# A change to a kernel

A Trainium2 kernel in raw Bass. Each change is traced through the code before it is run; then its result is given, and at the end why.

## The inputs

The reference program's inputs, by name, type and shape:

~~~text
L0_attn_x: float32 [2, 1024, 512]
L0_attn_wq: float32 [512, 4096]
L0_attn_wk: float32 [512, 1024]
L0_attn_wv: float32 [512, 1024]
L0_attn_wo: float32 [4096, 512]
L0_ffn_w12: float32 [1024, 512]
L0_ffn_b12: float32 [1024]
L0_ffn_w3: float32 [512, 512]
L0_ffn_b3: float32 [512]
L0_c: float32 [2, 512]
L0_wmod: float32 [512, 3072]
~~~

## The kernel

This version passes the check below. Parts that the changes do not touch are left out, as marked.

~~~python
from contextlib import ExitStack
import concourse.bass as bass
from concourse import mybir
P = 128
F32 = mybir.dt.float32
F32R = mybir.dt.float32r
U8 = mybir.dt.uint8
ALU = mybir.AluOpType
ACT = mybir.ActivationFunctionType
AX = mybir.AxisListType
EPS = 1e-5
MIN_GATE = 0.25
LOWEST = -3.4028234663852886e38
class Frame:
    def __init__(self, eng, s, regs=None, least=None):
        self.eng, self.s, self.regs, self.least, self.turn = eng, s, regs, least, 0
        if regs is not None:
            for per, reg in regs["base"].items():
                eng.reg_mul(reg, s, per)
    def wait(self, sem, per, k):
        if self.regs is None:
            if per * self.s + k > 0:
                self.eng.wait_ge(sem, per * self.s + k)
            return
        assert per * self.least + k > 0, (per, k)
        reg = self.regs["tmp"][self.turn % len(self.regs["tmp"])]
        self.turn += 1
        self.eng.reg_add(reg, self.regs["base"][per], k)
        self.eng.wait_ge(sem, reg)
    def stand(self):
        if self.regs is not None:
            self.eng.nop(nofuse=True)
def loop_registers(eng, name, pers):
    return {"base": {per: eng.alloc_register(f"{name}_x{per}") for per in pers},
            "tmp": [eng.alloc_register(f"{name}_t{i}") for i in range(8)]}
def adaln_block(nc, x, wq, wk, wv, wo, w12, b12, w3, b3, cond, wmod, cos, sin, x1_spill, out):
    B, SEQ, D = x.shape
    DH = cos.shape[0]
    NKV = wk.shape[1] // DH
    G = wq.shape[1] // DH // NKV
    M = w3.shape[0]
    KT = D // P
    NT = SEQ // P
    CH = 4
    CT = CH * P
    SCALE = float(DH) ** -0.5
    assert (B, NT, KT, G, DH, M, D) == (2, 8, 4, 4, 128, 512, 512)
    STEPS = B * NKV
    with ExitStack() as ctx:
        def sb(name, shape, dt):
            return ctx.enter_context(nc.sbuf_tensor(name, shape, dt))
        def sem(name):
            return ctx.enter_context(nc.semaphore(name))
        base = {}
        def sbr(name, shape, dt):
            base[name] = nc.sbuf_base
            return sb(name, shape, dt)
        def over(name, region, offset, shape, dt):
            return nc.alloc_sbuf_tensor_at(name, shape, dt, offset=base[region] + offset)
        hT = sb("hT", [P, 2, KT, SEQ], F32R)
        wp = sb("wp", [P, 2, 6, 512], F32R)
        wos = sb("wos", [P, 2, G, D], F32R)
        qT = [sbr(f"qT{i}", [P, 2, G, CT], F32R) for i in range(2)]
        kv = sb("kv", [P, 2, 2, SEQ], F32R)
        y = sbr("y", [P, NT, D], F32)
        tab = sbr("tab", [P, 2, SEQ], F32)
        bc = sb("bc", [P, 3, B, D], F32)
        st = sb("st", [P, 5, 512], F32)
        rA = sb("rA", [P, 3, 512], F32)
        rB = sb("rB", [P, 3, 512], F32)
        pr = sb("pr", [P, 2, G, P], F32)
        pT = sbr("pT", [P, 2, G, P], F32R)
        pm = sbr("pm", [P, 2, 2, G, P], F32R)
        oT = sbr("oT", [P, 2, G, P], F32R)
# ... lines 75 to 82 stand in the diff
        csil = sb("csil", [P, KT, B], F32)
        half = sb("half", [P, 1], F32)
        stat = sb("stat", [P, 2, 6], F32)
        mv = sb("mv", [P, 2, 4], F32)
        mx = sb("mx", [P, 2, G], F32)
        nb = sb("nb", [P, 2, G], F32)
        sums = sb("sums", [P, 2, G], F32)
        rs = sb("rs", [P, 2, G], F32)
# ... lines 91 to 97 left out
        x1a = over("x1a", "tab", 0, [P, CH, D], F32)
        x1b = over("x1b", "pm", 0, [P, CH, D], F32)
        pS = ctx.enter_context(nc.psum_tensor("pS", [P, 1024], F32))
        pTr, pAv, pOp, pXx, pP0, pP1 = (ctx.enter_context(nc.psum_tensor(n, [P, 512], F32))
                                        for n in ("pTr", "pAv", "pOp", "pXx", "pP0", "pP1"))
        pP = [pP0, pP1]
        s_const, s_tab, s_b3, s_c = sem("s_const"), sem("s_tab"), sem("s_b3"), sem("s_c")
# ... lines 105 to 113 stand in the diff
        r_cos, r_sin, r_sum, r_hi = sem("r_cos"), sem("r_sin"), sem("r_sum"), sem("r_hi")
        w_in = [sem(f"w_in{i}") for i in range(5)]
        w_hi, w_lo = sem("w_hi"), sem("w_lo")
        x_in = [sem(f"x_in{i}") for i in range(2)]
        l_stat, l_var, l_rstd, l_norm, l_hi = (sem(n) for n in ("l_stat", "l_var", "l_rstd", "l_norm", "l_hi"))
        s_gated, s_fin, s_zero = sem("s_gated"), sem("s_fin"), sem("s_zero")
        s_spill = [sem(f"s_spill{i}") for i in range(NT)]
        x1_in = [sem(f"x1_in{i}") for i in range(2)]
        f_pe, f_silu, f_x4, f_hi, f_lo, f_out, f_gated, f_res, f_resb = (sem(n) for n in (
            "f_pe", "f_silu", "f_x4", "f_hi", "f_lo", "f_out", "f_gated", "f_res", "f_resb"))
        s_store = [sem(f"s_store{i}") for i in range(5)]
# ... lines 125 to 130 stand in the diff
        PER_J, PER_U, PER_W, PER_R, PER_V = 12, NT, 10, 10, 2
        def jbase(b):
            return 14 + 8 * b
        def batch_of(s0):
            return s0 // NKV
        LN0, LN_TILES = 14, 8
        FFN_JOB = jbase(1) + PER_J * STEPS - 6
# ... lines 138 to 145 left out
        TURN = [8, 9, 10, 11, "K", "Q0", 12, "Q1", "Q2", 13, "Q3", "V", 14, 15]
        TURN_NOW = {4: (9, 10), 5: ("K", "Q0"), 6: ("Q1", "Q2"), 7: ("Q3", "V")}
        TURN_LATE = {3: (8,), 4: (11,), 5: (12,), 6: (13,), 7: (14, 15)}
        def turn_job(name):
            return TURN.index(name) + jbase(0) + PER_J * (NKV - 1) + 6
        def ln_job(L):
# ... lines 152 to 155 left out
            if L < 16:
                return TURN.index(L) + jbase(0) + PER_J * (NKV - 1) + 6
# ... lines 158 to 170 left out
        def ln_dst(L, part):
            if L < 16:
                return hT[:, part, :, (L % 8) * P:(L % 8 + 1) * P]
            i = L - 16
            return qT[(i // 4) % 2][:, part, :, (i % 4) * P:(i % 4 + 1) * P]
        def weight_pieces(u):
            if u == 2:
                return [(6 + h, (wos[:, 0, h], wos[:, 1, h])) for h in range(G)]
            slots = {3: (0, 1, 2), 4: (3, 4), 5: (5,)}[u]
            return [(10 + i, (wp[:, 0, i, :], wp[:, 1, i, :])) for i in slots]
        @block.tensor
        def _(pe):
            def mm3(o, hi_l, lo_l, hi_r, lo_r, start, stop):
                nc.tensor.matmul(o, hi_l, hi_r, start=start, stop=False, skip_group_check=True)
                nc.tensor.matmul(o, hi_l, lo_r, start=False, stop=False, skip_group_check=True)
                return nc.tensor.matmul(o, lo_l, hi_r, start=False, stop=stop, skip_group_check=True)
            def trans(f, u):
# ... lines 188 to 195 stand in the diff
                if b == 1 and u == 0:
# ... lines 197 to 210 stand in the diff
                f.wait(u_mask, PER_U, u + 1)
                f.wait(j_done, PER_J, jbase(b) + (6 if t >= CH else 0) + PER_J * (u // NT))
                for own in ((1, 0) if t else (0,)):
                    tt = t - own
                    v_hi, v_lo = (kv[:, i, 1, tt * P:(tt + 1) * P] for i in range(2))
                    last = mm3(pAv[:], v_hi, v_lo, pm[:, own, 0].rearrange("p h q -> p (h q)"),
                               pm[:, own, 1].rearrange("p h q -> p (h q)"), own == 1 or t == 0, own == 0)
                last.then_inc(u_av, 1)
            def out_proj(f, u):
                f.wait(u_olo, PER_U, u + 1)
                f.wait(w_lo, PER_W, 10 * (u // NT) + 10)
                f.wait(u_y, PER_U, u + 1)
                for h in range(G):
                    last = mm3(pOp[:], oT[:, 0, h], oT[:, 1, h], wos[:, 0, h], wos[:, 1, h], h == 0, h == G - 1)
                last.then_inc(u_op, 1)
            def bank_free(f, per, j, r=None):
                f.wait(j_act, per, j - 1)
                if r is None:
                    f.wait(j_done, per, j - 1)
                elif r:
                    f.wait(r_cos, PER_R, r)
            def project(f, name, ch, j, w, r=None):
                bank_free(f, PER_J, j, r)
                f.wait(w_lo, PER_W, w)
                i = SLOT[name]
                o = pP[j % 2]
                for k in range(KT):
                    last = mm3(o[:], wp[:, 0, i, k * P:(k + 1) * P], wp[:, 1, i, k * P:(k + 1) * P],
                               hT[:, 0, k, ch * CT:(ch + 1) * CT], hT[:, 1, k, ch * CT:(ch + 1) * CT],
                               k == 0, k == KT - 1)
                last.then_inc(j_pe, 1)
            def turn_rope(name):
                before = (["Q3", "V"] + TURN)[TURN.index(name)]
                if before in SLOT and before != "V":
                    return PER_R * (NKV - 1) + (10 if before in TURN[:TURN.index(name)] else 5) + SLOT[before] + 1
                return 0
            def turn_v(f, j):
                f.wait(j_act, PER_J, j + 1)
                f.wait(j_done, PER_J, j - 5)
                for t in range(CH):
                    last = nc.tensor.transpose(pXx[:, t * P:(t + 1) * P], rB[:, j % 3, t * P:(t + 1) * P], ident[:])
                last.then_inc(v_turn, 1)
            def ln_transpose(L):
                j = ln_job(L)
                r = 0
                if L == 4:
                    r = SLOT["Q3"] + 1
# ... lines 258 to 263 left out
                for k in range(KT):
                    last = nc.tensor.transpose(pP[j % 2][:, k * P:(k + 1) * P], xh[:, L % 2, k * P:(k + 1) * P],
                                               ident[:])
                last.then_inc(j_pe, 1)
            def weight_transpose(i):
                j = FFN_JOB + i
                W = 10 * STEPS + i
                bank_free(Frame(pe, 0), 0, j)
                pe.wait_ge(w_in[W % 5], 16 * (W // 5 + 1))
                for k in range(KT):
                    last = nc.tensor.transpose(pP[j % 2][:, k * P:(k + 1) * P], st[:, W % 5, k * P:(k + 1) * P],
                                               ident[:])
                last.then_inc(j_pe, 1)
# ... lines 277 to 281 left out
            def slot_jobs(f, u, b):
                js, second = u // NT, u % NT >= CH
                for name in JOBS_OF_U[u % CH]:
                    project(f, name, 0 if second else 1,
                            jbase(b) + (6 if second else 0) + PER_J * js + SLOT[name],
                            10 * (js + second) + SLOT[name] + 1,
                            PER_R * js + (10 if second else 5) + SLOT[name] - 1 if SLOT[name] >= 2 else None)
            def slot_late(f, u, b):
                js, second = u // NT, u % NT >= CH
                if u % CH == 3:
                    turn_v(f, jbase(b) + (6 if second else 0) + PER_J * js + SLOT["V"])
# ... lines 293 to 302 left out
            def mod_row(r):
# ... lines 304 to 307 left out
                for k in range(KT):
                    last = nc.tensor.matmul(row_banks[r], csil[:, k, :], wm[w][:, k, :],
                                            start=(k == 0), stop=(k == KT - 1))
                last.then_inc(s_row, 1)
            def mod_columns(kind, copied):
                for i in range(2):
                    pe.wait_ge(s_rowc, copied + i)
                    for k in range(KT):
# ... lines 316 to 322 stand in the diff
            mod_row(0)
            ln_transpose(0)
            ln_transpose(1)
            mod_row(1)
            mod_columns(0, 1)
            ln_transpose(2)
            ln_transpose(3)
            mod_row(2)
            pe.wait_ge(j_done, 4)
            f0 = Frame(pe, 0)
            for name in SLOT:
                project(f0, name, 0, 4 + SLOT[name], SLOT[name] + 1, SLOT[name] - 1 if SLOT[name] >= 2 else None)
# ... lines 335 to 352 left out
            regs = loop_registers(pe, "pe", (PER_J, PER_U, PER_W))
            for b in range(B):
                s0 = b * NKV
                f = Frame(pe, s0)
                def first_jobs(u):
                    if b == 0:
                        if u == 0:
                            pe.wait_ge(j_done, 10)
                            mod_columns(2, 3)
                        gates(u)
                    if u == 0:
                        pe.wait_ge(j_done, ln_job(8 * b + 7) + 1)
# ... lines 365 to 369 left out
                with nc.tensor.Fori(s0, s0 + NKV - 1) as s:
                    f = Frame(pe, s, regs, s0)
# ... lines 372 to 374 left out
                for u in range(2, CH):
# ... lines 376 to 380 left out
                for u in range(CH, NT):
                    def jobs():
                        if b == 0:
                            for name in TURN_NOW[u]:
# ... lines 385 to 387 left out
                                if name == "K":
                                    pe.wait_ge(j_done, ln_job(11) + 1)
                                j = turn_job(name)
                                project(Frame(pe, 0), name, 0, j, PER_W * (NKV - 1) + 10 + SLOT[name] + 1,
# ... lines 392 to 405 left out
            def ff_up(i, between=lambda: None):
                c, mp = i // 4, i % 4
                if mp == 0:
                    pe.wait_ge(j_done, ln_job(16 + 4 * c + 3) + 1)
# ... lines 410 to 412 left out
                banks = [pS[:, 0:512], pS[:, 512:1024]] if i % 2 == 0 else [pTr[:], pAv[:]]
                q = qT[c % 2]
                for part in range(2):
                    m = mp + 4 * part
                    for k in range(KT):
                        last = mm3(banks[part], hT[:, 0, k, m * P:(m + 1) * P], hT[:, 1, k, m * P:(m + 1) * P],
                                   q[:, 0, k, :], q[:, 1, k, :], k == 0, k == KT - 1)
                    if part == 0:
                        between()
                last.then_inc(f_pe, 1)
            def x4_of(c):
                return wos if c % 2 == 0 else kv[:].rearrange("p i a (m t) -> p i (a m) t", m=2)
            def ff_down(i):
# ... lines 426 to 429 left out
                o = [pOp, pXx][i % 2]
                x4 = x4_of(c)
                for m in range(4):
                    last = mm3(o[:], x4[:, 0, m, t * P:(t + 1) * P], x4[:, 1, m, t * P:(t + 1) * P],
                               wp[:, 0, m, :], wp[:, 1, m, :], m == 0, m == 3)
                last.then_inc(f_out, 1)
            fl = Frame(pe, STEPS)
# ... lines 437 to 443 stand in the diff
            def last_unit():
                out_proj(fl, -1)
                pe.wait_ge(u_y, PER_U * STEPS + 1)
            pe.wait_ge(u_plo, PER_U * STEPS)
            ff_up(1, last_unit)
            ln_transpose(20)
            ln_transpose(21)
# ... lines 451 to 462 left out
        def _(act):
            def split_weight(f, dst, W, slot):
                f.wait(w_in[slot], 32, 16 * (W // 5 + 1))
                nc.scalar.copy(dst, st[:, slot, :]).then_inc(w_hi, 1)
            def result_hi(f, u):
                f.wait(u_av, PER_U, u + 1)
                nc.scalar.copy(oT[:, 0].rearrange("p h q -> p (h q)"), pAv[:]).then_inc(u_ohi, 1)
            def p_hi(f, u):
# ... lines 471 to 488 stand in the diff
                f.wait(j_done, PER_J, j - 2)
                r = j % 3
                nc.scalar.copy(rB[0:64, r, :], pP[j % 2][64:128, :])
# ... lines 492 to 499 stand in the diff
                nc.scalar.copy(rB[:, j % 3, :], pP[j % 2][:]).then_inc(j_act, 1)
            def v_hi(f, ch, v):
                f.wait(v_turn, PER_V, v)
                nc.scalar.copy(kv[:, 0, 1, ch * CT:(ch + 1) * CT], pXx[:]).then_inc(v_half, 1)
            def jobs_act(f, u, b, js=0):
                t = u % NT
                a = t < CH
                ch = 1 if a else 0
                jb = jbase(b) + (0 if a else 6) + PER_J * js
                rb = (5 if a else 10) + PER_R * js
                def sw(n):
                    swap(f, jb + SLOT[n])
                def hi(n):
                    rope_hi(f, n, ch, jb + SLOT[n], rb + SLOT[n] + 1)
                if t % CH == 0:
                    sw("K"), sw("Q0")
                elif t % CH == 1:
                    hi("K"), hi("Q0"), sw("Q1")
                elif t % CH == 2:
                    hi("Q1"), sw("Q2"), sw("Q3")
                else:
                    hi("Q2"), hi("Q3"), v_copy(f, jb + 5), v_hi(f, ch, PER_V * js + (2 if a else 3))
            def ln_act(L):
# ... lines 523 to 526 left out
                if j >= 3:
                    act.wait_ge(j_done, j - 2)
                for k in range(KT):
                    last = nc.scalar.activation(rA[:, j % 3, k * P:(k + 1) * P], pP[j % 2][:, k * P:(k + 1) * P],
                                                ACT.Identity, bias=modT[:, kind, k, b:b + 1],
                                                scale=modT[:, kind + 1, k, b:b + 1])
                last.then_inc(j_act, 1)
# ... lines 534 to 536 left out
                nc.scalar.copy(ln_dst(L, 0), rA[:, j % 3, :].rearrange("p (k t) -> p k t", k=KT)).then_inc(l_hi, 1)
            def weight_tr_act(i):
                j = FFN_JOB + i
                act.wait_ge(j_pe, j + 1)
                dst = hT[:, 0, :, i * P:(i + 1) * P] if i < 8 else wp[:, 0, 0:4, (i - 8) * P:(i - 7) * P]
                last = nc.scalar.copy(dst, pP[j % 2][:].rearrange("p (k t) -> p k t", k=KT))
                last.then_inc(j_act, 1)
# ... lines 544 to 546 left out
                else:
                    if i == 12:
                        act.wait_ge(s_modT, 2)
                    ln_act(4 + i)
            def splits(f, u, b):
                for k, dst in weight_pieces(u):
                    if k >= 10:
# ... lines 554 to 561 stand in the diff
                if prev:
                    p_hi(f, u - 1)
                exps(f, u)
                jobs()
                if split and u in (3, 4, 5):
                    splits(f, u, b)
            act.dma_start(c8[:], cond.rearrange("b (k p) -> (b k) p", p=P)).then_inc(s_c, 16)
# ... lines 569 to 572 left out
            nc.scalar.activation(cT[:, 0].rearrange("p b k -> p (b k)"), pXx[:, 0:B * KT], ACT.Exp, scale=-1.0
                                 ).then_inc(s_cact, 1)
            def row_copy(r, slot):
                act.wait_ge(s_row, r + 1)
                nc.scalar.copy(crow[:, slot, :], row_banks[r]).then_inc(s_rowc, 1)
            def gate_copies(pair):
                for i in (2 * pair, 2 * pair + 1):
                    act.wait_ge(s_gate, i + 1)
                    nc.scalar.copy(bc[:, i // 2, i % 2, :], gate_banks[i]).then_inc(s_bc, 1)
# ... lines 582 to 590 left out
            for name in SLOT:
                j = 4 + SLOT[name]
                if name != "V":
                    swap(f0, j)
                if name not in ("K",):
                    prev_name = list(SLOT)[SLOT[name] - 1]
                    rope_hi(f0, prev_name, 0, j - 1, SLOT[prev_name] + 1)
# ... lines 598 to 606 left out
            regs = loop_registers(act, "act", (PER_J, PER_U, PER_W, PER_V, 32))
            for b in range(B):
# ... lines 609 to 616 left out
                with nc.scalar.Fori(s0, s0 + NKV - 1) as s:
                    f = Frame(act, s, regs, s0)
# ... lines 619 to 621 left out
                for u in range(2, NT):
                    def jobs():
                        if u < CH:
                            jobs_act(f, u, b)
                        elif b == 0:
# ... lines 627 to 629 left out
                            for name in TURN_NOW[u]:
                                if name in SLOT and name != "V":
# ... lines 632 to 634 left out
                            for name in TURN_NOW[u]:
                                if name in SLOT and name not in ("Q3", "V"):
                                    rope_hi(fz, name, 0, turn_job(name), r7 + SLOT[name] + 1)
# ... lines 638 to 640 left out
                    if b == 0 and u >= 3:
                        if u == 7:
                            v_hi(Frame(act, 0), 0, PER_V * (NKV - 1) + 3)
                            ln_act(14)
                            rope_hi(Frame(act, 0), "Q3", 0, turn_job("Q3"), PER_R * (NKV - 1) + 10 + SLOT["Q3"] + 1)
# ... lines 646 to 649 left out
                    if b == 1 and u >= CH:
# ... lines 651 to 653 left out
            fl = Frame(act, STEPS)
# ... lines 655 to 658 left out
            def ff_act(i):
# ... lines 660 to 663 left out
                bank = pS[:, 0:512] if i % 2 == 0 else pTr[:]
                nc.scalar.activation(pr[:, i % 2].rearrange("p h q -> p (h q)"), bank, ACT.Silu,
                                     bias=b12T[:, mp:mp + 1]).then_inc(f_silu, 1)
# ... lines 667 to 669 left out
                if c == 0 and mp == 0:
                    act.wait_ge(u_op, PER_U * STEPS)
                x4 = wos if c % 2 == 0 else kv[:].rearrange("p i a (m t) -> p i (a m) t", m=2)
                nc.scalar.copy(x4[:, 0, mp, :], rB[:, i % 3, :]).then_inc(f_hi, 1)
# ... lines 674 to 678 left out
        def _(dve):
            def result_lo(f, u):
                f.wait(u_ohi, PER_U, u + 1)
                nc.vector.tensor_tensor(oT[:, 1].rearrange("p h q -> p (h q)"), pAv[:],
                                        oT[:, 0].rearrange("p h q -> p (h q)"), ALU.subtract).then_inc(u_olo, 1)
            def p_lo(f, u):
                f.wait(u_phi, PER_U, u + 1)
# ... lines 686 to 701 stand in the diff
            def recip(f, u):
                f.wait(u_exp, PER_U, u + 1)
                nc.vector.reciprocal(rs[:, u % 2, :], sums[:, u % 2, :]).then_inc(u_rsum, 1)
            def rope_cos(f, ch, j):
                f.wait(j_act, PER_J, j + 1)
                f.wait(j_done, PER_J, j - 2)
                nc.vector.tensor_tensor(rA[:, j % 3, :], pP[j % 2][:], tab[:, 0, ch * CT:(ch + 1) * CT],
                                        ALU.mult).then_inc(r_cos, 1)
            def rope_sum(f, j, r):
                f.wait(r_sin, PER_R, r)
                f.wait(r_cos, PER_R, r)
                nc.vector.tensor_tensor(rA[:, j % 3, :], rA[:, j % 3, :], rB[:, j % 3, :], ALU.add
# ... lines 714 to 722 stand in the diff
                                        kv[:, 0, 1, ch * CT:(ch + 1) * CT], ALU.subtract).then_inc(j_done, 1)
            def add_y(f, u, b):
                t = u % NT
                f.wait(u_op, PER_U, u + 1)
                dve.wait_ge(s_zero, 1 + (NT if b else 0))
                nc.vector.tensor_tensor(y[:, t, :], y[:, t, :], pOp[:], ALU.add).then_inc(u_y, 1)
            def jobs_dve(f, u, b, mid, js=0):
                t = u % NT
                a = t < CH
                ch = 1 if a else 0
                jb = jbase(b) + (0 if a else 6) + PER_J * js
                rb = (5 if a else 10) + PER_R * js
                def cos_(n):
                    rope_cos(f, ch, jb + SLOT[n])
                def sum_(n):
                    rope_sum(f, jb + SLOT[n], rb + SLOT[n] + 1)
                def lo(n):
                    rope_lo(f, n, ch, jb + SLOT[n], rb + SLOT[n] + 1)
                if t % CH == 0:
                    mid(), cos_("K"), cos_("Q0")
                elif t % CH == 1:
                    sum_("K"), sum_("Q0"), mid(), lo("K"), lo("Q0"), cos_("Q1")
                elif t % CH == 2:
                    sum_("Q1"), mid(), lo("Q1"), cos_("Q2"), cos_("Q3")
                else:
                    sum_("Q2"), sum_("Q3"), mid(), lo("Q2"), lo("Q3")
            def late_dve(f, u, js=0):
                if u % CH == 3:
                    a = u % NT < CH
                    v_lo(f, 1 if a else 0, PER_V * js + (2 if a else 3))
# ... lines 753 to 765 left out
            def ln_apply(L):
# ... lines 767 to 769 left out
                nc.vector.tensor_scalar(xh[:, L % 2, :], ln_src(L), mv[:, L % 2, 0:1], mv[:, L % 2, 3:4],
                                        ALU.subtract, ALU.mult).then_inc(l_norm, 1)
# ... lines 772 to 774 left out
            def ln_lo(L):
                j = ln_job(L)
                if L < 4:
                    dve.wait_ge(j_act, j + 1)
                    nc.vector.tensor_copy(ln_dst(L, 0), rA[:, j % 3, :].rearrange("p (k t) -> p k t", k=KT)
                                          ).then_inc(l_hi, 1)
                dve.wait_ge(l_hi, L + 1)
                nc.vector.tensor_tensor(ln_dst(L, 1), rA[:, j % 3, :].rearrange("p (k t) -> p k t", k=KT),
                                        ln_dst(L, 0), ALU.subtract).then_inc(j_done, 1)
            def weight_tr_lo(i):
                j = FFN_JOB + i
                dve.wait_ge(j_act, j + 1)
                dst, hi = ((hT[:, a, :, i * P:(i + 1) * P] if i < 8 else wp[:, a, 0:4, (i - 8) * P:(i - 7) * P])
                           for a in (1, 0))
                nc.vector.tensor_tensor(dst, pP[j % 2][:].rearrange("p (k t) -> p k t", k=KT), hi, ALU.subtract
                                        ).then_inc(j_done, 1)
# ... lines 791 to 795 left out
            def split_weight(f, dst, W, slot):
                f.wait(w_hi, PER_W, W + 1)
                nc.vector.tensor_tensor(dst[1], st[:, slot, :], dst[0], ALU.subtract).then_inc(w_lo, 1)
            def splits(f, u):
                for k, dst in weight_pieces(u):
                    split_weight(f, dst, k, k % 5)
# ... lines 802 to 814 left out
                    add_y(f, u - 2, b2)
                late()
            dve.wait_ge(s_cact, 1)
            nc.vector.tensor_scalar(cT[:, 0], cT[:, 0], 1.0, None, ALU.add).then_inc(s_cdve, 1)
            dve.wait_ge(s_cdve, 1)
            nc.vector.reciprocal(cT[:, 1], cT[:, 0]).then_inc(s_cdve, 1)
            dve.wait_ge(s_cdve, 2)
# ... lines 822 to 828 stand in the diff
            def mod_out(kind):
                nc.vector.tensor_copy(modT[:, kind], pXx[:, 8 * kind:8 * kind + 8].rearrange(
                    "p (k b) -> p k b", k=KT))
                return nc.vector.tensor_scalar(modT[:, kind + 1], pXx[:, 8 * kind + 8:8 * kind + 16].rearrange(
                    "p (k b) -> p k b", k=KT), 1.0, None, ALU.add)
            dve.wait_ge(s_mod, 1)
            mod_out(0).then_inc(s_modT, 1)
# ... lines 836 to 840 left out
            def gate_row(gate):
                bank, g = row_banks[2 + gate], grow[:, gate, :]
                dve.wait_ge(s_row, gate + 3)
                nc.vector.tensor_scalar(g, bank, 0.0, 0.5, ALU.is_ge, ALU.subtract).then_inc(s_gdve, 1)
# ... lines 845 to 852 left out
            names = list(SLOT)
# ... lines 854 to 856 left out
                    rope_lo(f0, names[i - 1], 0, 3 + i, i)
                rope_sum(f0, 4 + i, i + 1)
                if i in (2, 3):
                    ln_apply(2 + i)
                if i in (1, 2):
                    ln_stats(3 + i)
            rope_lo(f0, "Q3", 0, 8, 5)
# ... lines 864 to 870 stand in the diff
                def first_jobs(u, mid):
                    if (b, u) == (0, 0):
                        dve.wait_ge(s_mod, 2)
                        mod_out(2).then_inc(s_modT, 1)
                    jobs_dve(f, u, b, mid)
                for u in range(2):
                    unit_step(f, u, b, lambda mid: first_jobs(u, mid), prev=s0 > 0 or u > 0, prev2=s0 > 0)
# ... lines 878 to 883 left out
                with nc.vector.Fori(s0, s0 + NKV - 1) as s:
                    f = Frame(dve, s, regs, s0)
# ... lines 886 to 889 left out
                for u in range(2, NT):
                    def jobs(mid):
                        if u < CH:
# ... lines 893 to 897 left out
                        elif b == 0:
                            fz, r7 = Frame(dve, 0), PER_R * (NKV - 1) + 10
                            names = [n for n in TURN_NOW[u] if n in SLOT and n != "V"]
# ... lines 901 to 911 left out
                            for name in names:
                                rope_sum(fz, turn_job(name), r7 + SLOT[name] + 1)
                            for name in names:
                                rope_lo(fz, name, 0, turn_job(name), r7 + SLOT[name] + 1)
# ... lines 916 to 925 left out
                    def late():
                        if u < CH:
# ... lines 928 to 934 left out
                        elif b == 0:
                            if u == 7:
                                v_lo(Frame(dve, 0), 0, PER_V * (NKV - 1) + 3)
# ... lines 938 to 950 left out
            fl = Frame(dve, STEPS)
# ... lines 952 to 957 left out
            def ff_x4(i):
# ... lines 959 to 963 left out
                bank = pS[:, 512:1024] if i % 2 == 0 else pAv[:]
                nc.vector.scalar_tensor_tensor(out=rB[:, i % 3, :], in0=bank, scalar=b12T[:, 4 + mp:5 + mp],
                                               in1=pr[:, i % 2].rearrange("p h q -> p (h q)"), op0=ALU.add,
                                               op1=ALU.mult).then_inc(f_x4, 1)
            def ff_lo(i):
                c, mp = i // 4, i % 4
                dve.wait_ge(f_hi, i + 1)
                x4 = wos if c % 2 == 0 else kv[:].rearrange("p i a (m t) -> p i (a m) t", m=2)
                nc.vector.tensor_tensor(x4[:, 1, mp, :], rB[:, i % 3, :], x4[:, 0, mp, :], ALU.subtract
# ... lines 973 to 995 left out
        def _(pool):
            def mask(f, u):
                f.wait(u_plo, PER_U, u + 1)
                f.wait(u_av, PER_U, u)
                f.stand()
                for own in ((0, 1) if u % NT else (0,)):
                    for part in range(2):
                        sign, op = (1, ALU.is_ge) if own == 0 else (-1, ALU.is_gt)
                        last = nc.gpsimd.affine_select(out=pm[:, own, part], in_=pT[:, part], compare_op=op,
                                                       fill=0.0, base=0, pattern=[[0, G], [sign, P]],
                                                       channel_multiplier=-sign)
                last.then_inc(u_mask, 1)
            def normalise(f, u):
                f.wait(u_rsum, PER_U, u + 1)
                nc.gpsimd.tensor_tensor(pr[:, u % 2], pr[:, u % 2],
                                        rs[:, u % 2, :].unsqueeze(2).to_broadcast([P, G, P]), ALU.mult
                                        ).then_inc(u_norm, 1)
            def rope_sin(f, ch, j):
                f.wait(j_act, PER_J, j + 1)
                nc.gpsimd.tensor_tensor(rB[:, j % 3, :], rB[:, j % 3, :], tab[:, 1, ch * CT:(ch + 1) * CT],
                                        ALU.mult).then_inc(r_sin, 1)
            def jobs_pool(f, u, b, js=0):
                t = u % NT
                jb = jbase(b) + (0 if t < CH else 6) + PER_J * js
                for name in JOBS_OF_U[t % CH]:
                    if name != "V":
                        rope_sin(f, 1 if t < CH else 0, jb + SLOT[name])
# ... lines 1023 to 1031 left out
            def finish(f, u, b):
                t = u % NT
                f.wait(u_y, PER_U, u + 2)
# ... lines 1035 to 1040 left out
            def spill(t):
                pool.wait_ge(s_fin, t + 1)
                pool.dma_start(x1_spill[t * P:(t + 1) * P, :], y[:, t, :]).then_inc(s_spill[t], 16)
            def clear_y(t):
                pool.wait_ge(s_spill[t], 16)
                pool.memset(y[:, t, :], 0.0).then_inc(s_zero, 1)
            def residual_bias(i):
                pool.wait_ge(l_norm, 16 + i + 1)
# ... lines 1049 to 1063 stand in the diff
            pool.wait_ge(s_tab, 32)
            for j in range(4, 9):
                rope_sin(f0, 0, j)
                if j in (5, 6):
                    ln_rstd(j - 1)
            ln_rstd(6)
            ln_rstd(7)
            pool.wait_ge(s_row, 4)
            pool.memset(y[:, 0:NT // 2], 0.0).then_inc(u_y, 1)
            pool.memset(y[:, NT // 2:NT], 0.0).then_inc(s_zero, 1)
            regs = loop_registers(pool, "pool", (PER_J, PER_U))
            for b in range(B):
# ... lines 1076 to 1087 left out
                with nc.gpsimd.Fori(s0, s0 + NKV - 1) as s:
                    f = Frame(pool, s, regs, s0)
# ... lines 1090 to 1092 left out
                for u in range(2, NT):
                    def jobs():
                        if u < CH:
                            jobs_pool(f, u, b)
                        elif b == 0:
                            for name in TURN_NOW[u]:
                                if name in SLOT and name not in ("Q3", "V"):
# ... lines 1100 to 1120 left out
            fl = Frame(pool, STEPS)
# ... lines 1122 to 1139 left out
        def _(sp):
            def load_piece(f, W, src):
                slot = W % 5
                f.wait(w_lo, PER_W, W - 4)
                f.stand()
                sp.dma_start(st[:, slot, :] if src.shape[-1] == 512 and len(src.shape) == 2 else
                             st[:, slot, :].rearrange("p (k n) -> p k n", k=KT), src).then_inc(w_in[slot], 16)
            def column_piece(w, col):
                return w.rearrange("(k p) n -> p k n", p=P)[:, :, bass.ds(col, DH)]
            def load_wo(f, g):
                for h in range(G):
                    load_piece(f, 6 + h, wo[bass.ds(g * (G * DH) + h * DH, DH), :])
            def load_proj(f, g, W):
                load_piece(f, W, column_piece(wk, g * DH))
                for h in range(G):
                    load_piece(f, W + 1 + h, column_piece(wq, g * (G * DH) + h * DH))
                load_piece(f, W + 5, column_piece(wv, g * DH))
            def load_x(i):
                kind, t = xseq[i]
                if i >= 2:
                    before, tb = xseq[i - 2]
                    sp.wait_ge(l_norm if before == "ln" else s_fin, tb + 1)
# ... lines 1162 to 1170 left out
            for h in range(G):
# ... lines 1172 to 1187 left out
            regs = loop_registers(sp, "sp", (PER_W,))
            for b in range(B):
                s0 = b * NKV
                with nc.sync.Fori(s0, s0 + NKV - 1) as s:
                    f = Frame(sp, s, regs, s0)
# ... lines 1193 to 1198 left out
                if b == 0:
# ... lines 1200 to 1202 left out
                    for h in range(1, G):
# ... lines 1204 to 1209 left out
            for i in range(12):
                W = 10 * STEPS + i
                if W - 5 >= 10 * STEPS:
# ... lines 1213 to 1219 left out
                if i == 8:
                    sp.wait_ge(j_done, jbase(1) + PER_J * (STEPS - 1) + 5)
                    for t in range(4):
                        sp.wait_ge(s_spill[t], 16)
                    sp.dma_start(x1a[:], x1_spill[0:CT, :].rearrange("(t p) d -> p t d", p=P)
# ... lines 1225 to 1229 left out
            sp.wait_ge(u_av, PER_U * STEPS)
            sp.dma_start(x1b[:], x1_spill[CT:2 * CT, :].rearrange("(t p) d -> p t d", p=P)).then_inc(x1_in[1], 16)
# ... lines 1232 to 1262 left out
~~~

## The check

Each version is built for the chip and then run in the instruction-level simulator with its race detector on. The run must end, and the outputs must be finite and agree with the reference within bounds. A version can fail by a data race, a semaphore race, a deadlock, NaN or inf, wrong values, a read of memory that it has not written, or a refusal by the build. The simulator fills memory that was never written with NaN and refuses most reads of bytes that still belong to an earlier tile.

## Change 1, to the kernel above

~~~diff
--- before.py
+++ after.py
@@ -75,8 +75,7 @@
         xin = sb("xin", [P, 2, D], F32)
         xh = sbr("xh", [P, 2, D], F32)
         ident = sb("ident", [P, P], F32)
-        lowest = sb("lowest", [P, P], F32)
-        older = sb("older", [P, P], U8)
+        swapped = sb("swapped", [P, 2, 64], U8)
         modT = sb("modT", [P, 4, KT, B], F32)
         b12T = sb("b12T", [P, 8], F32)
         cT = sb("cT", [P, 2, B, KT], F32)
@@ -105,9 +104,9 @@
         s_wm = [sem(f"s_wm{i}") for i in range(6)]
         s_cT, s_cact, s_cdve, s_row, s_rowc, s_mod, s_modT, s_gdve, s_gate, s_bc = (sem(n) for n in (
             "s_cT", "s_cact", "s_cdve", "s_row", "s_rowc", "s_mod", "s_modT", "s_gdve", "s_gate", "s_bc"))
-        (u_scores, u_own, u_merge, u_max, u_nbias, u_exp, u_rsum, u_norm, u_trans, u_phi, u_plo, u_mask, u_av,
+        (u_scores, u_fill, u_merge, u_max, u_nbias, u_exp, u_rsum, u_norm, u_trans, u_phi, u_plo, u_mask, u_av,
          u_ohi, u_olo, u_op, u_y) = (sem(n) for n in (
-             "u_scores", "u_own", "u_merge", "u_max", "u_nbias", "u_exp", "u_rsum", "u_norm", "u_trans", "u_phi",
+             "u_scores", "u_fill", "u_merge", "u_max", "u_nbias", "u_exp", "u_rsum", "u_norm", "u_trans", "u_phi",
              "u_plo", "u_mask", "u_av", "u_ohi", "u_olo", "u_op", "u_y"))
         j_pe, j_act, j_done = sem("j_pe"), sem("j_act"), sem("j_done")
         v_turn, v_half = sem("v_turn"), sem("v_half")
@@ -125,6 +124,12 @@
         ROW_BLOCK = [0, 1, 2, 5, 3, 4]
         row_banks = [bank[0:B, :] for bank in (pTr, pAv, pOp, pAv, pTr, pOp)]
         gate_banks = [pAv[:], pOp[:], pXx[:], pAv[:]]
+        def window(a, hp):
+            return 512 * a + 256 * hp
+        def halves(first, step, width):
+            return bass.AP(pS, first, [[1024, P], [512 + step, 2], [256, 2], [1, width]])
+        def blocks(q, part):
+            return q[:, part].rearrange("p h q -> p (h q)").rearrange("p (t h q) -> p t h q", t=2 * CH, h=G)
         block = ctx.enter_context(nc.Block())
         SLOT = {"K": 0, "Q0": 1, "Q1": 2, "Q2": 3, "Q3": 4, "V": 5}
         JOBS_OF_U = [("K", "Q0"), ("Q1",), ("Q2", "Q3"), ("V",)]
@@ -188,8 +193,10 @@
                 f.wait(u_norm, PER_U, u + 1)
                 f.wait(u_phi, PER_U, u)
                 f.wait(u_plo, PER_U, u)
-                for h in range(G):
-                    last = nc.tensor.transpose(pTr[:, h * P:(h + 1) * P], pr[:, u % 2, h, :], ident[:])
+                for i in range(G):
+                    last = nc.tensor.transpose(
+                        pTr[:].rearrange("p (h a q) -> p a h q", h=G, a=2)[:, i // 2, 2 * (i % 2):2 * (i % 2) + 2, :],
+                        pr[:, u % 2, i, :], ident[:].rearrange("p (h q) -> p h q", h=2))
                 last.then_inc(u_trans, 1)
             def scores(f, u, b):
                 t = u % NT
@@ -197,14 +204,16 @@
                     pe.wait_ge(j_done, turn_job("Q3") + 1)
                 else:
                     f.wait(j_done, PER_J, jbase(b) - 1 + (6 if t >= CH else 0) + PER_J * (u // NT))
-                f.wait(u_merge, PER_U, u)
+                f.wait(u_exp, PER_U, u)
                 q = qT[t // CH]
-                qs = slice((t % CH) * P, (t % CH + 1) * P)
-                lo = 0 if t else P
-                ks = slice(t * P - P + lo, t * P + P)
-                for h in range(G):
-                    last = mm3(pS[:, h * 256 + lo:(h + 1) * 256], q[:, 0, h, qs], q[:, 1, h, qs],
-                               kv[:, 0, 0, ks], kv[:, 1, 0, ks], True, True)
+                for a in range(2):
+                    lo = 0 if t else P - 64 * a
+                    ks = slice(t * P - P + 64 * a + lo, t * P + 64 * a + 64)
+                    for hp in range(2):
+                        at = window(a, hp)
+                        q_hi, q_lo = (blocks(q, i)[:, 2 * (t % CH) + a, 2 * hp:2 * hp + 2, :].rearrange(
+                            "p h q -> p (h q)") for i in range(2))
+                        last = mm3(pS[:, at + lo:at + 192], q_hi, q_lo, kv[:, 0, 0, ks], kv[:, 1, 0, ks], True, True)
                 last.then_inc(u_scores, 1)
             def p_times_v(f, u, b):
                 t = u % NT
@@ -316,7 +325,7 @@
                         at = 8 * (kind + i) + 2 * k
                         last = nc.tensor.transpose(pXx[:, at:at + B], crow[:, i, k * P:(k + 1) * P], ident[0:B, 0:B])
                 last.then_inc(s_mod, 1)
-            pe.wait_ge(s_const, 4)
+            pe.wait_ge(s_const, 5)
             pe.wait_ge(s_c, 16)
             nc.tensor.transpose(pXx[:, 0:B * KT], c8[:], ident[0:B * KT, 0:B * KT]).then_inc(s_cT, 1)
             pe.wait_ge(s_cdve, 3)
@@ -437,7 +446,7 @@
             pe.wait_ge(j_done, FFN_JOB + 12)
             p_times_v(fl, -2, 1)
             trans(fl, -1)
-            pe.wait_ge(u_merge, PER_U * STEPS)
+            pe.wait_ge(u_exp, PER_U * STEPS)
             out_proj(fl, -2)
             ff_up(0)
             p_times_v(fl, -1, 1)
@@ -471,18 +480,14 @@
                 f.wait(u_trans, PER_U, u + 1)
                 f.wait(u_mask, PER_U, u)
                 nc.scalar.copy(pT[:, 0].rearrange("p h q -> p (h q)"), pTr[:]).then_inc(u_phi, 1)
-            def own_tile(f, u):
-                f.wait(u_scores, PER_U, u + 1)
-                f.wait(u_trans, PER_U, u - 1)
-                nc.scalar.copy(pr[:, u % 2], pS[:].rearrange("p (h a k) -> p h a k", h=G, a=2)[:, :, 1, :]
-                               ).then_inc(u_own, 1)
             def exps(f, u):
                 f.wait(u_nbias, PER_U, u + 1)
-                f.wait(u_norm, PER_U, u - 1)
-                for h in range(G):
-                    last = nc.scalar.activation(pr[:, u % 2, h, :], pr[:, u % 2, h, :], ACT.Exp,
-                                                bias=nb[:, u % 2, h:h + 1], scale=SCALE,
-                                                accum_out=sums[:, u % 2, h:h + 1])
+                f.wait(u_trans, PER_U, u - 1)
+                for i in range(G):
+                    at = window(i // 2, i % 2) + 64 * (i // 2)
+                    last = nc.scalar.activation(pr[:, u % 2, i, :], pS[:, at:at + P], ACT.Exp,
+                                                bias=nb[:, u % 2, i:i + 1], scale=SCALE,
+                                                accum_out=sums[:, u % 2, i:i + 1])
                 last.then_inc(u_exp, 1)
             def swap(f, j):
                 f.wait(j_pe, PER_J, j + 1)
@@ -492,8 +497,12 @@
                 nc.scalar.copy(rB[64:128, r, :], pP[j % 2][0:64, :]).then_inc(j_act, 1)
             def rope_hi(f, name, ch, j, r):
                 f.wait(r_sum, PER_R, r)
-                dst = kv[:, 0, 0, ch * CT:(ch + 1) * CT] if name == "K" else qT[ch][:, 0, SLOT[name] - 1, :]
-                nc.scalar.copy(dst, rA[:, j % 3, :]).then_inc(r_hi, 1)
+                if name == "K":
+                    dst, src = kv[:, 0, 0, ch * CT:(ch + 1) * CT], rA[:, j % 3, :]
+                else:
+                    dst = blocks(qT[ch], 0)[:, :, SLOT[name] - 1, :]
+                    src = rA[:, j % 3, :].rearrange("p (t q) -> p t q", q=64)
+                nc.scalar.copy(dst, src).then_inc(r_hi, 1)
             def v_copy(f, j):
                 f.wait(j_pe, PER_J, j + 1)
                 f.wait(j_done, PER_J, j - 2)
@@ -554,8 +563,8 @@
                         f.wait(j_pe, PER_J, jbase(b) + k - 10 + 1)
                     split_weight(f, dst[0], k, k % 5)
             def unit_step(f, u, b, jobs, prev=True, prev2=True, split=True):
-                own_tile(f, u)
                 if u == 2:
+                    f.wait(u_scores, PER_U, u + 1)
                     splits(f, u, b)
                 if prev2:
                     result_hi(f, u - 2)
@@ -686,16 +695,19 @@
                 nc.vector.tensor_tensor(pT[:, 1].rearrange("p h q -> p (h q)"), pTr[:],
                                         pT[:, 0].rearrange("p h q -> p (h q)"), ALU.subtract).then_inc(u_plo, 1)
             def merge(f, u):
-                f.wait(u_own, PER_U, u + 1)
+                f.wait(u_scores, PER_U, u + 1)
                 f.stand()
-                before = pS[:].rearrange("p (h a k) -> p h a k", h=G, a=2)[:, :, 0, :]
                 if u % NT == 0:
-                    before = lowest[:].unsqueeze(1).to_broadcast([P, G, P])
-                nc.vector.copy_predicated(pr[:, u % 2], older[:].unsqueeze(1).to_broadcast([P, G, P]), before
-                                          ).then_inc(u_merge, 1)
+                    nc.vector.memset(pS[:, 0:512].rearrange("p (h k) -> p h k", h=2)[:, :, 0:P], LOWEST)
+                    nc.vector.memset(pS[:, 512:1024].rearrange("p (h k) -> p h k", h=2)[:, :, 0:64], LOWEST
+                                     ).then_inc(u_fill, 1)
+                    f.wait(u_fill, 1, u // NT + 1)
+                    f.stand()
+                nc.vector.copy_predicated(halves(0, P, 64), swapped[:].unsqueeze(2).to_broadcast([P, 2, 2, 64]),
+                                          halves(P, -P, 64)).then_inc(u_merge, 1)
                 f.wait(u_merge, PER_U, u + 1)
-                nc.vector.tensor_reduce(mx[:, u % 2, :], pr[:, u % 2], AX.X, ALU.max, negate=True
-                                        ).then_inc(u_max, 1)
+                nc.vector.tensor_reduce(mx[:, u % 2, :].rearrange("p (a h) -> p a h", a=2), halves(0, 64, P),
+                                        AX.X, ALU.max, negate=True).then_inc(u_max, 1)
                 f.wait(u_max, PER_U, u + 1)
                 nc.vector.tensor_scalar(nb[:, u % 2, :], mx[:, u % 2, :], SCALE, None, ALU.mult
                                         ).then_inc(u_nbias, 1)
@@ -714,9 +726,13 @@
                                         ).then_inc(r_sum, 1)
             def rope_lo(f, name, ch, j, r):
                 f.wait(r_hi, PER_R, r)
-                dst, hi = ((kv[:, i, 0, ch * CT:(ch + 1) * CT] if name == "K" else qT[ch][:, i, SLOT[name] - 1, :])
-                           for i in (1, 0))
-                nc.vector.tensor_tensor(dst, rA[:, j % 3, :], hi, ALU.subtract).then_inc(j_done, 1)
+                if name == "K":
+                    src = rA[:, j % 3, :]
+                    dst, hi = (kv[:, i, 0, ch * CT:(ch + 1) * CT] for i in (1, 0))
+                else:
+                    src = rA[:, j % 3, :].rearrange("p (t q) -> p t q", q=64)
+                    dst, hi = (blocks(qT[ch], i)[:, :, SLOT[name] - 1, :] for i in (1, 0))
+                nc.vector.tensor_tensor(dst, src, hi, ALU.subtract).then_inc(j_done, 1)
             def v_lo(f, ch, v):
                 f.wait(v_half, PER_V, v)
                 nc.vector.tensor_tensor(kv[:, 1, 1, ch * CT:(ch + 1) * CT], pXx[:],
@@ -822,7 +838,10 @@
             nc.vector.tensor_tensor(csil[:].rearrange("p k b -> p b k"),
                                     pXx[:, 0:B * KT].rearrange("p (b k) -> p b k", b=B), cT[:, 1], ALU.mult
                                     ).then_inc(s_cdve, 1)
-            nc.vector.tensor_copy(older[:], rA[:, 2, 0:P]).then_inc(s_cdve, 1)
+            for a in range(2):
+                nc.vector.tensor_copy(swapped[0:64, a, :], rA[0:64, 2, P * a:P * a + 64])
+                nc.vector.tensor_copy(swapped[64:128, a, :], rA[64:128, 2, P * a + 64:P * a + P]
+                                      ).then_inc(s_cdve, 1)
             f0 = Frame(dve, 0)
             for L in range(4):
                 ln_norm(L)
@@ -864,7 +883,7 @@
             v_lo(f0, 0, 1)
             ln_stats(6), ln_lo(4), ln_apply(6), ln_stats(7), gate_row(1), ln_lo(5), ln_apply(7), ln_lo(6), ln_lo(7)
             nc.vector.tensor_copy(sel[:], ident[0:B, 0:B].unsqueeze(2).to_broadcast([B, B, P])).then_inc(s_gdve, 1)
-            regs = loop_registers(dve, "dve", (PER_J, PER_U, PER_W, PER_V))
+            regs = loop_registers(dve, "dve", (PER_J, PER_U, PER_W, PER_V, 1))
             for b in range(B):
                 s0 = b * NKV
                 f = Frame(dve, s0)
@@ -1049,15 +1068,16 @@
                 pool.wait_ge(s_bc, 6)
                 nc.gpsimd.tensor_tensor(x1_tile(i), x1_tile(i), bc[:, 2, i // NT, :], ALU.add).then_inc(f_resb, 1)
             pool.memset(ident[:], 0.0).then_inc(s_const, 1)
-            pool.memset(rA[:, 2, 0:P], 1.0).then_inc(s_const, 1)
-            pool.memset(lowest[:], LOWEST)
+            pool.memset(rA[:, 2, 0:2 * P], 1.0).then_inc(s_const, 1)
             pool.memset(half[:], -0.5)
             pool.wait_ge(s_const, 2)
             nc.gpsimd.affine_select(out=ident[:], in_=ident[:], compare_op=ALU.not_equal, fill=1.0, base=0,
                                     pattern=[[-1, P]], channel_multiplier=1).then_inc(s_const, 1)
-            nc.gpsimd.affine_select(out=rA[:, 2, 0:P], in_=rA[:, 2, 0:P], compare_op=ALU.is_gt, fill=0.0, base=0,
-                                    pattern=[[1, P]], channel_multiplier=-1).then_inc(s_const, 1)
-            pool.wait_ge(s_const, 4)
+            nc.gpsimd.affine_select(out=rA[:, 2, 0:P], in_=rA[:, 2, 0:P], compare_op=ALU.is_ge, fill=0.0, base=0,
+                                    pattern=[[-1, P]], channel_multiplier=1).then_inc(s_const, 1)
+            nc.gpsimd.affine_select(out=rA[:, 2, P:2 * P], in_=rA[:, 2, P:2 * P], compare_op=ALU.is_gt, fill=0.0,
+                                    base=0, pattern=[[1, P]], channel_multiplier=-1).then_inc(s_const, 1)
+            pool.wait_ge(s_const, 5)
             for L in range(4):
                 ln_rstd(L)
             f0 = Frame(pool, 0)
~~~

### Trace

1. Hunks in order.
 - `lowest`, `older` go; `swapped` [P,2,64] U8 comes.
 - `u_own` becomes `u_fill`.
 - Helpers `window`, `halves`, `blocks` address pS and qT.
 - `trans` writes pTr through a 3-D view.
 - `scores` waits on `u_exp`, not `u_merge`, and writes four windows of up to 192 columns.
 - The PE wait on `s_const` rises to 5; the tail waits on `u_exp`.
 - ACT loses `own_tile`; `exps` reads pS and writes pr.
 - `rope_hi`, `rope_lo` store Q in 64-query blocks.
 - `unit_step` keeps a `u_scores` wait at u == 2.
 - `merge` fills, predicates and reduces inside pS.
 - DVE builds `swapped` and gets a register for per 1.
 - Pool builds two masks in rA[:, 2, 0:256].

2. Are the score windows right? At t=3, a=0, `ks` is 256..447, 192 keys; a=1 gives 320..511. `window` gives 0, 256, 512, 768, and 192 columns from each stay inside 2 KiB banks. At t=0, a=0: `lo` is 128, keys 0..63, columns 128..191. At t=0, a=1: `lo` is 64, keys 0..127, columns 64..191. Widths match the operands. Each `mm3` opens with start and finishes before the next group in that bank opens; the Trainium skill's PSUM page says `first_mm` clears bits and not data, so the finished window keeps its sums.

3. Does the fold choose the right key? `halves(0, P, 64)` addresses 0 and 640 plus 256 per head pair; `halves(P, -P, 64)` addresses 128 and 512. For a=0, columns 0..63 take 128..191 where k <= q; for a=1, columns 128..191 take 0..63 where k > q. The reduce `halves(0, 64, P)` starts at 0 and 576; `exps` starts at window + 64*(i//2), so 0, 256, 576, 832. In both halves column j holds a key congruent to j modulo 128, as the mask on pT expects. The four statistics are indexed i = 2a + hp everywhere, which agrees.

4. Is `swapped` oriented properly? Rows 0..63 take columns 0..63 of each rA mask, rows 64..127 take columns 64..127, so both heads of a pair get the same 64 by 64 triangle. The first select keeps p - k >= 0, the second k - p > 0. Both fit step 3.

5. Who writes the old-key columns at t=0? `memset(... [:, :, 0:P], LOWEST)` covers columns 0..127 of windows 0 and 256, and the second covers 0..63 of 512 and 768. With step 2 every byte that the merge, reduce and exp read is written. The exp of a scaled LOWEST plus bias is zero, without infinity.

6. Does `u_fill` count correctly? Unit 0 of step 0 waits for 0 + 0 + 1 = 1. In the loop u=8 at s=0 waits 1*0 + 1 + 1 = 2; at s=6 it waits 8, the last step's fill. For b=1 the counting runs on through s. Only the second memset increments; the skill calls VectorE strict FIFO, and the following wait precedes the predicate. The register for per 1 is allocated, and the assertion sees 0 + 2 > 0.

7. Are the new operands legal? `copy_predicated` takes one PSUM tensor, the data, with its mask in SBUF, and writes 4-byte elements to PSUM; that keeps the one-PSUM-input rule. Source and destination columns are disjoint. The reduce and activations also have one PSUM input. The partition step is 1024, one row of pS. All three free dimensions match [2,2,64].

8. Does pS collide between engines? PE writes unit u after `f.wait(u_exp, PER_U, u)`, so exps(u-1) has ended. DVE starts at `u_scores` u+1, and ACT reads after `u_nbias` u+1. The three hand over strictly, memsets included. For FFN the tail waits `u_exp` at 128, which is every unit.

9. Which guards went with `own_tile`? exps(u) overwrites pr[u%2] under `u_trans` u-1, so trans(u-2) has read it. That transpose waited on `u_norm`, which waited on `u_rsum`, so sums and rs are also free. nb[u%2] is rewritten after scores(u), hence after exps(u-1), which covers exps(u-2). At u == 2, the retained `u_scores` wait still guards the wos split. Those chains replace the removed ones.

10. Could the later release of scores form a cycle? The loop order of PE is left out, but the tail shows the shift: p_times_v(-2), trans(-1), out_proj(-2) belong to the step after the last unit. So before scores(u), PE has at least issued p_times_v(u-3), trans(u-2) and out_proj(u-3). exps(u-1) follows result_hi(u-3) and p_hi(u-2) on ACT; these need just those. mask(u-3), needed by p_hi(u-2), waits on p_times_v(u-4). merge(u-1) sits behind at most add_y(u-3). Splits at u=3 precede exps(4) and need projections K, Q0, Q1, issued at units 0 and 1; V, needed at u=5, is issued at 3. No edge leads back to scores(u).

11. Does the Q layout agree between writers and readers? `blocks` places element (t,h,q) at 256t + 64h + q. Both rope writers use [:, :, head, :] with a source split into eight blocks of 64. The reader takes block 2*(t%4)+a and two adjacent heads, contiguous, so the flattening holds. K stays unchanged. Writes to qT[1] start at unit 1 after exps(1), long after scores(7) of the preceding step; qT[0] is rewritten from unit 5, after units 0..3. The FFN reuse writes its own layout before reading it.

12. Does the transpose put the queries back? Output i lands at h*128 + a*64 + q with h in 2*(i%2)..+1 and a = i//2. The identity has the same [2,64] free shape. The resulting columns are (h, query), so p_times_v needs no change. fp32 elements avoid the skill's half-word pairing.

13. Are the constants ordered? Pool now reaches `s_const` 5; PE waits for 5 and starts s_cT, ACT's s_cact and then DVE, so both masks exist before the copies. `s_cdve` ends at 5, while the printed PE wait is for 3. ACT next writes rA slot 2 at j=2, behind a transpose of xh that DVE normalises after the copies in FIFO order. The exact l_norm wait in `ln_transpose` is in omitted lines. Merge reads `swapped` after j_done increments that DVE made later.

14. Weighing: no printed line gives a fault. The riskiest new access is PE overwriting pS while ACT still reads it for exp; `f.wait(u_exp, PER_U, u)` closes it. The in-place PSUM predicate is the remaining builder uncertainty, along with omitted waits. The forecast is a pass.

Verdict before the run: it passes the check (chance of passing: 80 in 100).

### Result

The version passed the check. It also gave the right result on a Trainium2 chip.

## Why change 1 passed

A near version failed with a data race:

~~~text
RaceCondition: Single-core race (core 0)
WRITE(wos) without proper synchronization with prior op READ(wos) which is PE instruction #629, but this WRITE is only synchronized with PE instructions through #626.
Prior Instruction I-1010 :  PE Matmult out=[dt.float32@pOp_set:[[512, 128], [1, 512]]] in=[dt.float32r@wos_set:[[4096, 128], [1, 512]], dt.float32r@oT_set+512:[[1024, 128], [1, 128]]] start_tensor_calc=False stop_tensor_calc=False tile_size=(128, 128) tile_position=(0, 0) 
Current Instruction I-3638 : ACT TensorCopy wait:S[w_in1]>=R[Activation_act_t0] out=[dt.float32r@wos_set:[[4096, 128], [1, 512]]] in=[dt.float32@st_set+512:[[2560, 128], [1, 512]]]  update:S[w_hi]++1
~~~

From that version to this one:

~~~diff
--- before.py
+++ after.py
@@ -565,4 +565,5 @@
             def unit_step(f, u, b, jobs, prev=True, prev2=True, split=True):
                 if u == 2:
+                    f.wait(u_scores, PER_U, u + 1)
                     splits(f, u, b)
                 if prev2:
~~~

The easiest break lay in removing `own_tile`. It opened each ACT unit with `f.wait(u_scores, PER_U, u + 1)`, and in the kernel before this change that wait also kept the `wos` split at `u == 2` behind PE. The change keeps the same wait in `unit_step`, just before `splits(f, u, b)`.

The near version lacks that one line. There the first copy of the splits is k = 6, slot 6 % 5 = 1: its source is `st_set+512`, its wait is on `w_in1`, and its destination is `wos[:, 0, 0]`, as in I-3638. The other side, I-1010, writes pOp from `oT[:, 1, 0]` and `wos[:, 0, 0]`: the third matmul of `mm3` at h = 0 in `out_proj`.

`w_in` shows only that the new weights have arrived in `st`; the old reader has not necessarily finished. ACT was synchronized with PE through #626, short of #629. The reader is likely `out_proj` of the preceding step's last unit, issued between scores(1) and scores(2).

The rule comes from two places: in the code, `u_scores` is incremented by the last scores matmul; the Trainium skill's TensorE page says that matmuls complete in program order. Reaching u + 1 therefore covers earlier PE reads of `wos`.

The trace in hindsight. The forecast was right. Step 9 decided it: "the retained `u_scores` wait still guards the wos split". It did not name `out_proj` as the reader, and step 14 ranked the pS overwrite as riskier; the near version shows how exposed `wos` was.

Step 10 inferred PE order from the tail, since the loop lines are left out. Steps 6 and 8 take NKV as 8 (8 fills for b=0, 128 units); the printed shape of `wk` and the printed assertion on DH fix it. Step 13 named its left-out wait.

The result settles the builder doubt over the predicate inside PSUM, the deadlock question of step 10 and the omitted waits for this check. The chip run gave the right result.

To carry over. When a stage is removed because its data now stays elsewhere, list every later write on that engine that relied on the stage's wait, including writes to unrelated buffers such as reloaded weights. An arrival semaphore for the new data does not show that old readers have finished for which the load's issuer did not wait.
